# A change to a kernel

A Trainium2 kernel in raw Bass. Each change is traced through the code before it is run; then its result is given, and at the end why.

## The inputs

From the reference program:

~~~python
kernel_name = 'mk_cond_seq_d4_seqx_r4_5c7849'
~~~

The reference program's inputs, by name, type and shape:

~~~text
x: float32 [16, 256, 256]
cond_1024: float32 [16, 256]
mask_BxSxSx11_ik0: int32 [16, 256, 256, 11]
L0_cond_Wm: float32 [256, 1536]
L0_cond_bm: float32 [1536]
L0_cond_Lam_re: float32 [64]
L0_cond_Lam_im: float32 [64]
L0_cond_B_re: float32 [64, 256]
L0_cond_B_im: float32 [64, 256]
L0_cond_C_re: float32 [256, 64]
L0_cond_C_im: float32 [256, 64]
L0_cond_D_diag: float32 [256]
L0_cond_log_step: float32 [64]
L0_cond_Wc: float32 [256, 512]
L0_cond_bc: float32 [512]
L0_cond_W1: float32 [256, 1024]
L0_cond_b1: float32 [1024]
L0_cond_W2: float32 [1024, 256]
L0_cond_b2: float32 [256]
L1_cond_W_self: float32 [256, 512]
L1_cond_b_self: float32 [256]
L1_cond_w_bias: float32 [11]
L1_cond_b_bias: float32 []
L1_cond_Wq: float32 [2, 256, 256]
L1_cond_bq: float32 [2, 256]
L1_cond_Wk: float32 [2, 256, 256]
L1_cond_bk: float32 [2, 256]
L1_cond_Wout: float32 [2, 16, 16, 256]
L1_cond_bout: float32 [2, 256]
L2_cond_ada_w: float32 [256, 1536]
L2_cond_ada_b: float32 [1536]
L2_cond_ssm_w1: float32 [256, 256]
L2_cond_ssm_b1: float32 [256]
L2_cond_ssm_w2: float32 [256, 256]
L2_cond_ssm_b2: float32 [256]
L2_cond_ff_w1: float32 [256, 512]
L2_cond_ff_b1: float32 [512]
L2_cond_ff_w2: float32 [512, 256]
L2_cond_ff_b2: float32 [256]
L3_cond_norm1_w: float32 [256]
L3_cond_film1_w: float32 [256, 512]
L3_cond_film1_b: float32 [512]
L3_cond_q_w: float32 [256, 256]
L3_cond_q_b: float32 [256]
L3_cond_k_w: float32 [256, 256]
L3_cond_k_b: float32 [256]
L3_cond_v_w: float32 [256, 256]
L3_cond_v_b: float32 [256]
L3_cond_proj_w: float32 [256, 256]
L3_cond_proj_b: float32 [256]
L3_cond_norm2_w: float32 [256]
L3_cond_film2_w: float32 [256, 512]
L3_cond_film2_b: float32 [512]
L3_cond_mlp_w1: float32 [256, 1024]
L3_cond_mlp_b1: float32 [1024]
L3_cond_mlp_w2: float32 [1024, 256]
L3_cond_mlp_b2: float32 [256]
~~~

## The kernel

This version passes the check below. Parts that the changes do not touch are left out, as marked.

~~~python
from contextlib import ExitStack
import numpy as np
import concourse.bass as bass
from concourse import mybir
ALU = mybir.AluOpType
# ... lines 6 to 11 stand in the diff
B = 16
NTOK = 256
T = NTOK // P
D = 256
K = D // P
STATES = 64
HEADS, DH, NONGT, LABELS = 16, 16, 20, 11
HPC = 4
# ... lines 20 to 31 left out
MOD = {name: K * n for n, name in enumerate(MOD0 + MOD2 + MOD3)}
NMOD = K * len(MOD)
NMOD0, NMOD2, NMOD3 = K * len(MOD0), K * len(MOD2), K * len(MOD3)
# ... lines 35 to 41 left out
for _name, _n in [("bout0", D), ("bout1", D), ("proj_b", D), ("mlp_b2", D), ("w_bias", LABELS), ("b_bias", 1)]:
    ROWS[_name] = sum(n for _, n in ROWS.values()), _n
NROWS = sum(n for _, n in ROWS.values())
BIASED = ["ff0", "ssm", "ff2"]
GATES = ["s5", "ff0", "ssm", "ff2"]
MLPS = {
    "ff0": (1024, ACT.Gelu_apprx_tanh, "layer", 1e-5),
    "ssm": (256, ACT.Gelu, "layer", 1e-6),
# ... lines 50 to 55 stand in the diff
FIRST, TURNS = 3, 5
LAST = FIRST + 2 * TURNS
def build_program(nc, A, out):
    with ExitStack() as ctx:
        def sb(name, shape, dt=F32):
            return ctx.enter_context(nc.sbuf_tensor(name, shape, dt))
        def sem(name):
            return ctx.enter_context(nc.semaphore(name))
        PS = [ctx.enter_context(nc.psum_tensor(f"bank{i}", [P, 512], F32)) for i in range(8)]
# ... lines 65 to 68 left out
        cols = sb("cols", [P, NCOLS])
        rows = sb("rows", [P, NROWS])
        mod = sb("mod", [P, NMOD, B])
        MS = sb("MS", [P, len(NORMED), K, B])
        MH = sb("MH", [P, len(NORMED), K, B])
        one_ff = sb("one_ff", [P, K, B])
# ... lines 75 to 83 stand in the diff
        cosT = sb("cosT", [P, NTOK])
        sinT = sb("sinT", [P, NTOK])
        decay = sb("decay", [P, NTOK])
# ... lines 87 to 94 stand in the diff
        w_att = sb("w_att", [P, K, 4 * D])
        w_vp = sb("w_vp", [P, K, D])
        att_row = sb("att_row", [P, D])
        bout = sb("bout", [P, D])
        stats = sb("stats", [P, 2, T, 6])
        mv = sb("mv", [P, 2, 6, T])
# ... lines 101 to 103 left out
        xn = sb("xn", [P, 2, T, D])
        hT = sb("hT", [P, 2, K, NTOK])
        gT = sb("gT", [P, 2, 8, NTOK])
        upd = sb("upd", [P, 2, T, D])
        gates = sb("gates", [P, 2, 2, D])
        exT = sb("exT", [P, 2, T, NTOK])
# ... lines 110 to 119 stand in the diff
        zc = gT[:, :, 4, :]
        zs = gT[:, :, 5, :]
# ... lines 122 to 130 stand in the diff
        lab = carve(4 * NONGT)
        cbias = [carve(4 * NONGT).rearrange("p (d t m) -> p d t m", d=2, t=T) for _ in range(2)]
        sfA = carve(K * NTOK).rearrange("p (k n) -> p k n", k=K)
        sfT = [exT[:, i, :, :] for i in range(2)]
        kvrep = carve(K * HPC * NONGT).rearrange("p (k h m) -> p k h m", k=K, h=HPC)
        KB = [carve(4 * HPK * NONGT).rearrange("p (g h m) -> p g h m", g=4, h=HPK) for _ in range(2)]
        VB = [carve(2 * D)[0:HPC * NONGT, :].rearrange("p (d n) -> p d n", d=2) for _ in range(2)]
        sco = [carve(2 * HEADS * NONGT).rearrange("p (g m) -> p g m", m=NONGT) for _ in range(T)]
        prb = [carve(2 * HEADS * NONGT).rearrange("p (g m) -> p g m", m=NONGT) for _ in range(T)]
# ... lines 140 to 146 stand in the diff
        head_mask = sb("head_mask", [P, HPK, NONGT])
        v_mask = sb("v_mask", [HPC * NONGT, HPC, DH])
        qT = gT[:, :, 0:2, :]
        kT = gT[:, :, 2:4, :]
        vp = gT[:, :, 4:6, :]
        ex = gT[:, :, 6:8, :]
        amax = sb("amax", [P, 2, T])
# ... lines 154 to 166 stand in the diff
        act_setup = sem("act_setup")
        silu_ready = sem("silu_ready")
        mod0_psum = sem("mod0_psum")
        mod0_ready = sem("mod0_ready")
        s5_in_ready = sem("s5_in_ready")
        s5_inT_psum = sem("s5_inT_psum")
        s5_ready = sem("s5_ready")
        mod23_psum = sem("mod23_psum")
        gates0_ready = sem("gates0_ready")
        gates2_ready = sem("gates2_ready")
        gates_stored = sem("gates_stored")
        gates2_stored = sem("gates2_stored")
        stored = sem("stored")
        S = {}
        for n in ORDER:
# ... lines 182 to 190 left out
            S[n] = {k: sem(f"{n}_{k}") for k in names}
        gate_loaded = [sem(f"gate_loaded_{i}") for i in range(2)]
        adj_loaded = [sem(f"adj_loaded_{i}") for i in range(2)]
        stats_done, aggr_done, var_ready, rstd_ready, xn_ready = (
            sem(k) for k in ("stats_done", "aggr_done", "var_ready", "rstd_ready", "xn_ready"))
        for n in ("s5", "ff3"):
            S[n]["upd_ready"] = S[n]["out_read"]
        S["att"]["x_ready"] = S["att"]["out_read"]
# ... lines 199 to 208 stand in the diff
        ws_psum = sem("ws_psum")
        ws_ready = sem("ws_ready")
        block = ctx.enter_context(nc.Block())
        def prev(n):
            return S[ORDER[ORDER.index(n) - 1]]
        def wait_x(eng, n, b):
            if n == "s5":
                if isinstance(b, int) and b < 2:
                    eng.wait_ge(L["x0"], 16)
                else:
                    eng.wait_ge(L["x"], 16 * (B // 2 - 1))
            else:
                eng.wait_ge(prev(n)["x_ready"], b + 1)
        def steps(eng, one):
            for b in range(FIRST):
                one(b, b % 2)
            with eng.Fori(0, TURNS) as i:
                for j in range(2):
                    one(i * 2 + (FIRST + j), (FIRST + j) % 2)
            for b in range(LAST, B):
                one(b, b % 2)
        def hid_bank(banks, par, j):
            return j if banks == 4 else banks * par + j
        def loads(b, par):
# ... lines 233 to 242 stand in the diff
                sp.dma_start(dst, src).then_inc(s, 16)
# ... lines 244 to 266 stand in the diff
                        sp.wait_ge(S[n]["x_ready"], b - 1)
# ... lines 268 to 273 stand in the diff
              .then_inc(gates_stored, 16)
            sp.wait_ge(gates_stored, 16)
            load_gate("s5", 0)
            sp.wait_ge(gates2_ready, 1)
            sp.dma_start(gate_dram[:, 4 * D:8 * D], gate_rows[:, 2:4, :, :].rearrange("b g a d -> b (g a d)"))\
              .then_inc(gates2_stored, 16)
            def load_adj(b, par):
                if after(b, 2):
# ... lines 282 to 300 stand in the diff
                if isinstance(b, int):
                    sp.dma_start(ov[:, 2 * b:2 * b + 2, :], X[:, 2 * b:2 * b + 2, :]).then_inc(stored, 16)
                else:
                    sp.dma_start(ov[:, bass.ds(b * 2, 2), :], X[:, bass.ds(b * 2, 2), :]).then_inc(stored, 16)
            steps(sp, store)
            sp.wait_ge(stored, 16 * B)
        @block.gpsimd
        def _(pool):
# ... lines 309 to 317 left out
            pool.affine_select(out=head_mask[:, :, :], in_=head_mask[:, :, :], compare_op=ALU.is_ge, fill=0.0, base=0,
                               pattern=[[-DH, HPK], [0, NONGT]], channel_multiplier=1).then_inc(const_step, 1)
            pool.affine_select(out=v_mask[:, :, :], in_=v_mask[:, :, :], compare_op=ALU.is_ge, fill=0.0, base=0,
                               pattern=[[-NONGT, HPC], [0, DH]], channel_multiplier=1).then_inc(const_step, 1)
# ... lines 322 to 337 left out
            def s5_step(b, par):
                pool.wait_ge(s5["bu_ready"], 2 * (b + 1))
                pool.tensor_tensor(wrot[:, par, :], bu[:, par, 0, :], bu[:, par, 1, :], ALU.add)\
                    .then_inc(s5["rot_ready"], 1)
                pool.wait_ge(s5["scan_ready"], b + 1)
# ... lines 343 to 358 stand in the diff
                        gat_step(b, par)
                steps(pool, one)
                if follow:
                    begin(follow)
                if n in BIASED:
                    add_bias(n, B - 1, (B - 1) % 2)
            def gat_shift(b, t):
                pool.wait_ge(ga["smax_done"], T * b + (t + 1))
                pool.tensor_tensor(sco[t], sco[t], smax[t].unsqueeze(2).broadcast_to([P, 2 * HEADS, NONGT]),
                                   ALU.subtract).then_inc(ga["s_shifted"], 1)
            def gat_weights(b, t):
                pool.wait_ge(ga["srec_done"], T * b + (t + 1))
                pool.tensor_tensor(prb[t], prb[t], srec[t].unsqueeze(2).broadcast_to([P, 2 * HEADS, NONGT]),
                                   ALU.mult).then_inc(ga["w_ready"], 1)
# ... lines 373 to 381 left out
        def _(act):
            act.wait_ge(L["small"], 16 * 5)
            act.activation(sc[:, 0:1], col("log_step"), ACT.Exp).then_inc(act_setup, 1)
            act.wait_ge(setup_step, 1)
            act.activation(sc[:, 2:3], sc[:, 1:2], ACT.Exp).then_inc(act_setup, 1)
            act.activation(sig[:, :, :], cond[:, :, :], ACT.Exp, scale=-1.0).then_inc(silu_ready, 1)
# ... lines 388 to 390 left out
            def modulate(n, b, par):
                s, j = S[n], NORMED.index(n)
                act.wait_ge(s["xT_psum"], b + 1)
                if after(b, 2):
                    act.wait_ge(s5["bu_psum"], b - 1)
                for k in range(K):
# ... lines 397 to 405 stand in the diff
                    act.wait_ge(s["hid_psum"], b * banks + (j + 1))
                    bank = PS[2 + hid_bank(banks, par, j)]
                    for i in range(2):
# ... lines 409 to 414 stand in the diff
                    act.wait_ge(prev("gat")["xT_psum"], B)
                if after(b, 2):
                    act.wait_ge(S["gat"]["xT_psum"], b - 1)
                    act.wait_ge(ga["nz_ready"], b - 1)
                for t in range(T):
                    act.activation(xn[:, par, t, :], X[:, bass.ds(b * 2 + t, 1), :].rearrange("p o d -> p (o d)"),
                                   ACT.Copy, accum_out=rsum[:, par, t:t + 1]).then_inc(ga["xs_ready"], 1)
            def gat_xT(b, par):
                act.wait_ge(S["gat"]["xT_psum"], b + 1)
                if after(b, 2):
                    act.wait_ge(ga["sf_psum"], b - 1)
                act.activation(hT[:, par, :, :].rearrange("p k n -> p (k n)"), PS[0][:, :], ACT.Copy)\
                    .then_inc(S["gat"]["hT_ready"], 1)
            def gat_self(b, par):
# ... lines 429 to 431 left out
                for k in range(K):
                    act.activation(sfA[:, k, :], PS[2][:, k * NTOK:(k + 1) * NTOK], ACT.Identity,
                                   bias=col("b_self", k)).then_inc(ga["sfA_ready"], 1)
            def gat_q(b, par):
                if after(b, 2):
                    act.wait_ge(ga["s_psum"], T * (b - 1))
                for d in range(2):
                    act.wait_ge(ga["q_psum"], 2 * b + (d + 1))
                    for k in range(K):
                        act.activation(QT[par][:, d, k, :], PS[3 - d][:, k * NTOK:(k + 1) * NTOK], ACT.Identity,
                                       bias=col("bq", 2 * d + k)).then_inc(ga["q_ready"], 1)
            def gat_exp(b, par, t):
                act.wait_ge(ga["s_shifted"], T * b + (t + 1))
                if after(b, 1):
                    act.wait_ge(ga["wT_psum"], 4 * b)
                act.activation(prb[t], sco[t], ACT.Exp).then_inc(ga["exp_done"], 1)
            def gat_wT(b, par, t):
                if after(b, 1) and t == 0:
                    act.wait_ge(S["gat"]["out_psum"], b)
                for d in range(2):
                    act.wait_ge(ga["wT_psum"], 4 * b + (2 * t + d + 1))
                    act.activation(wT[0:HPC * NONGT, t, d, :], PS[7 - 7 * d][0:HPC * NONGT, :], ACT.Copy)\
                        .then_inc(ga["wT_ready"], 1)
            def att_qk(b, par):
                for m, (ready, psum, dst, bank, bias) in enumerate(
                        ((at["q_ready"], at["q_psum"], qT, PS[2], "q_b"), (at["k_ready"], at["k_psum"], kT, PS[3], "k_b"))):
                    act.wait_ge(psum, b + 1)
                    if after(b, 2) and m == 0:
                        act.wait_ge(at["s_psum"], b - 1)
                    for k in range(K):
                        act.activation(dst[:, par, k, :], bank[:, k * NTOK:(k + 1) * NTOK], ACT.Identity,
                                       bias=col(bias, k)).then_inc(ready, 1)
            def att_exp(b, par):
                act.wait_ge(at["nmax_done"], b + 1)
                if after(b, 2):
                    act.wait_ge(at["exT_psum"], b - 1)
                    act.wait_ge(at["arec_done"], b - 1)
                for t in range(T):
                    act.activation(ex[:, par, t, :], PS[4][:, t * NTOK:(t + 1) * NTOK], ACT.Exp,
                                   bias=nmax[:, par, t:t + 1], scale=D ** -0.5, accum_out=asum[:, par, t:t + 1])\
                        .then_inc(at["exp_done"], 1)
            def begin(n):
# ... lines 474 to 481 stand in the diff
            def phase(n, follow):
                if n == "gat":
                    gat_xT(1, 1)
                    gat_copy(2, 0)
                    gat_self(0, 0)
                    gat_q(0, 0)
                if n == "att":
                    att_qk(0, 0)
# ... lines 490 to 497 stand in the diff
                        if before_end(b, 2):
                            gat_xT(b + 2, par)
                        gat_exp(b, par, 0)
                        gat_exp(b, par, 1)
                        if before_end(b, 1):
                            gat_q(b + 1, 1 - par)
                        if before_end(b, 3):
# ... lines 505 to 518 left out
        def _(pe):
# ... lines 520 to 531 left out
            pe.wait_ge(L["small"], 16 * 5)
            pe.wait_ge(L["wmod0"], 16)
# ... lines 534 to 540 left out
            def transposes(n, b, par):
                s = S[n]
                if n == "gat":
                    pe.wait_ge(ga["xs_ready"], T * (b + 1))
                    bank = PS[0]
                    if after(b, 1):
                        pe.wait_ge(s["hT_ready"], b)
                    if after(b, 3):
                        pe.wait_ge(ga["wT_ready"], 4 * (b - 2))
                else:
                    pe.wait_ge(xn_ready, T * (nth(n, b) + 1))
                    bank = PS[par]
                    if n == "att" and after(b, 2):
                        pe.wait_ge(at["exT_ready"], b - 1)
                    if prev(n) is S["gat"] and not after(b, 1):
                        pe.wait_ge(ga["wT_ready"], 4 * B)
# ... lines 557 to 560 left out
                tr.then_inc(s["xT_psum"], 1)
            def gat_zero_rows(b, par):
                pe.wait_ge(ga["nz_ready"], b + 1)
# ... lines 564 to 568 left out
                mm.then_inc(ga["nz_psum"], 1)
# ... lines 570 to 575 left out
            def s5_in_mm(b, par):
                s = S["s5"]
                pe.wait_ge(s["hT_ready"], K * (b + 1))
                if after(b, 2):
                    pe.wait_ge(s5["bu_ready"], 2 * (b - 1))
                bank = out_bank("s5", b, par)
# ... lines 582 to 588 left out
            def s5_out_mm(b, par):
                bank = PS[6 + par]
                pe.wait_ge(s5["zc_ready"], b + 1)
                pe.wait_ge(s5["zs_ready"], b + 1)
                for t in range(T):
                    tok = slice(t * P, (t + 1) * P)
                    pe.matmul(bank[:, t * D:(t + 1) * D], zc[:, par, tok], s5_out[:, 0, :], start=False, stop=False,
                              skip_group_check=True)
                    mm = pe.matmul(bank[:, t * D:(t + 1) * D], zs[:, par, tok], s5_out[:, 1, :], start=False,
# ... lines 598 to 624 stand in the diff
                pe.wait_ge(S["gat"]["hT_ready"], b + 1)
                if after(b, 1):
                    pe.wait_ge(ga["q_ready"], 4 * b)
                for m in range(K):
                    group(PS[2][:, m * NTOK:(m + 1) * NTOK],
                          [(w_gat[:, k, m * P:(m + 1) * P], hT[:, par, k, :]) for k in range(K)],
# ... lines 631 to 669 left out
            def gat_wT(b, par, t):
                pe.wait_ge(ga["w_ready"], T * b + (t + 1))
                for d in range(2):
                    bank = PS[7 - 7 * d]
                    if t:
                        pe.wait_ge(ga["wT_ready"], 4 * b + (2 * t + d - 1))
                    elif not d:
                        if after(b, 1):
                            pe.wait_ge(ga["wT_ready"], 4 * b)
                        else:
                            pe.wait_ge(prev("gat")["out_read"], B)
                    elif before_end(b, 2):
                        pe.wait_ge(S["gat"]["hT_ready"], b + 3)
# ... lines 683 to 686 left out
                    tr.then_inc(ga["wT_psum"], 1)
            def gat_out(b, par):
                if after(b, 1):
                    pe.wait_ge(S["gat"]["out_read"], b)
# ... lines 691 to 715 left out
            def att_v(b, par):
                if after(b, 1):
                    pe.wait_ge(at["v_ready"], b)
# ... lines 719 to 724 left out
            def att_scores(b, par):
                pe.wait_ge(at["q_ready"], K * (b + 1))
                pe.wait_ge(at["k_ready"], K * (b + 1))
                if after(b, 1):
                    pe.wait_ge(at["exp_done"], T * b)
# ... lines 730 to 733 left out
            def att_exT(b, par):
                pe.wait_ge(at["exp_done"], T * (b + 1))
# ... lines 736 to 739 left out
                tr.then_inc(at["exT_psum"], 1)
            def att_out(b, par):
                bank = out_bank("att", b, par)
                pe.wait_ge(at["v_ready"], b + 1)
                pe.wait_ge(at["exT_ready"], b + 1)
# ... lines 745 to 748 left out
            def setup23():
                pe.wait_ge(L["wmod23"], 16)
# ... lines 751 to 755 left out
                pe.wait_ge(L["w_gat"], 32)
# ... lines 757 to 765 left out
            def setup_vp():
                pe.wait_ge(L["w_att"], 16)
# ... lines 768 to 771 left out
                           for k in range(K)])
                group(PS[5][:, 0:D], [(col("v_b", k).broadcast_to([P, P]), w_att[:, k, 3 * D:4 * D]) for k in range(K)],
                      ws_psum)
            def begin(n):
                transposes(n, 0, 0)
            def phase(n, follow):
# ... lines 778 to 784 stand in the diff
                    transposes(n, 1, 1)
                    gat_zero_rows(0, 0)
                    gat_self(0, 0)
                    gat_q(0, 0, 0)
                    gat_q(0, 0, 1)
# ... lines 790 to 853 left out
        def _(dve):
# ... lines 855 to 952 left out
            def mods23():
                dve.wait_ge(mod23_psum, 2)
# ... lines 955 to 979 left out
            def statistics(n, b, par):
# ... lines 981 to 988 left out
                dve.tensor_tensor(dif, mean_e, mean_o, ALU.subtract).then_inc(aggr_done, 1)
# ... lines 990 to 1003 left out
            def normalise(n, b, par):
                s, kind = S[n], NORMS[n][0]
                dve.wait_ge(rstd_ready, nth(n, b) + 1)
                if after(b, 2):
                    dve.wait_ge(s["xT_psum"], b - 1)
                for t in range(T):
                    xb = X[:, bass.ds(b * 2 + t, 1), :].rearrange("p o d -> p (o d)")
                    r = rstd[:, par, t:t + 1]
                    if kind == "rms":
                        ins = ts(xn[:, par, t, :], xb, r)
                    else:
                        ins = ts(xn[:, par, t, :], xb, mv[:, par, 0, t:t + 1], r, ALU.subtract, ALU.mult)
                    ins.then_inc(xn_ready, 1)
            def modulate(n, b, par):
                s, j = S[n], NORMED.index(n)
# ... lines 1019 to 1025 stand in the diff
                    ts(hT[:, par, k, :], PS[par][:, k * NTOK:(k + 1) * NTOK], MS[:, j, k, bass.ds(b, 1)],
                       MH[:, j, k, bass.ds(b, 1)], ALU.mult, ALU.add).then_inc(s["hT_ready"], 1)
            def gate(n, b, par):
                s = S[n]
                dve.wait_ge(s["out_psum"], b + 1)
                if n in GATES:
                    dve.wait_ge(gate_loaded[par], loads(b, par) + 8 * B * GATES.index(n))
# ... lines 1033 to 1050 left out
            def s5_scan(b, par):
                dve.wait_ge(s5["rot_ready"], b + 1)
                if after(b, 2):
                    dve.wait_ge(s5["zc_ready"], b - 1)
                    dve.wait_ge(S["s5"]["out_psum"], b - 1)
# ... lines 1056 to 1059 left out
            def gat_nz(b, par):
                dve.wait_ge(ga["xs_ready"], T * (b + 1))
                if after(b, 2):
                    dve.wait_ge(ga["nz_psum"], b - 1)
                ts(nz[:, par, :], rsum[:, par, :], 0.0, None, ALU.not_equal).then_inc(ga["nz_ready"], 1)
            def gat_labels(b, par):
                dve.wait_ge(adj_loaded[par], loads(b, par))
                wb = row("w_bias").unsqueeze(1).broadcast_to([P, 4 * NONGT, LABELS])
                dve.tensor_tensor(adj_w, adj[par], wb, ALU.mult).then_inc(ga["adj_w"], 1)
                dve.tensor_reduce(cnt, adj[par], AX.X, ALU.add).then_inc(ga["adj_used"], 1)
                dve.wait_ge(ga["adj_w"], b + 1)
                dve.tensor_reduce(lab, adj_w, AX.X, ALU.add).then_inc(ga["lab"], 1)
                dve.wait_ge(ga["adj_used"], b + 1)
                ts(pen, cnt, 0.0, NEG, ALU.is_le, ALU.mult).then_inc(ga["pen"], 1)
                dve.wait_ge(ga["lab"], b + 1)
                dve.wait_ge(ga["pen"], b + 1)
                stt(cbias[par].rearrange("p d t m -> p (d t m)"), lab, row("b_bias"), pen, ALU.add, ALU.add)\
                    .then_inc(ga["cb"], 1)
            def gat_sfT(b, par):
                dve.wait_ge(ga["sfA_ready"], K * (b + 1))
                dve.wait_ge(ga["nz_psum"], b + 1)
                if after(b, 2):
                    dve.wait_ge(S["gat"]["out_psum"], b - 1)
# ... lines 1083 to 1098 left out
            def gat_VB(b, par):
# ... lines 1100 to 1102 left out
                M = HPC * NONGT
# ... lines 1104 to 1107 left out
            def gat_bias(b, par, t):
# ... lines 1109 to 1112 left out
                for d in range(2):
                    ins = dve.tensor_tensor(
# ... lines 1115 to 1122 left out
                dve.tensor_reduce(ssum[t], prb[t], AX.X, ALU.add).then_inc(ga["ssum_done"], 1)
                dve.wait_ge(ga["ssum_done"], T * b + (t + 1))
                dve.reciprocal(srec[t], ssum[t]).then_inc(ga["srec_done"], 1)
            def gat_residual(b, par):
                dve.wait_ge(S["gat"]["out_psum"], b + 1)
                o = PS[6][:, :].rearrange("p (t d) -> p t d", t=T)
                dve.tensor_tensor(upd[:, par, :, :], o, bout[:, :].unsqueeze(1).broadcast_to([P, T, D]), ALU.add)\
                   .then_inc(S["gat"]["out_read"], 1)
                dve.wait_ge(S["gat"]["out_read"], b + 1)
                xb = X[:, bass.ds(b * 2, 2), :]
                stt(xb, upd[:, par, :, :], 0.0, xb, ALU.max, ALU.add).then_inc(S["gat"]["x_ready"], 1)
            def att_max(b, par):
                dve.wait_ge(at["s_psum"], b + 1)
                dve.tensor_reduce(amax[:, par, :], PS[4][:, :].rearrange("p (t m) -> p t m", t=T), AX.X, ALU.max)\
                   .then_inc(at["amax_done"], 1)
                dve.wait_ge(at["amax_done"], b + 1)
                if after(b, 2):
                    dve.wait_ge(at["exp_done"], T * (b - 1))
                ts(nmax[:, par, :], amax[:, par, :], -(D ** -0.5)).then_inc(at["nmax_done"], 1)
            def att_v(b, par):
                dve.wait_ge(at["v_psum"], b + 1)
                if after(b, 2):
                    dve.wait_ge(S["att"]["out_psum"], b - 1)
                dve.tensor_copy(vp[:, par, :, :].rearrange("p t d -> p (t d)"), PS[5][:, :]).then_inc(at["v_ready"], 1)
            def att_exT(b, par):
                dve.wait_ge(at["exT_psum"], b + 1)
                if after(b, 2):
                    dve.wait_ge(S["att"]["out_psum"], b - 1)
                dve.tensor_copy(exT[:, par, :, :].rearrange("p m n -> p (m n)"), PS[par][:, :])\
                   .then_inc(at["exT_ready"], 1)
                dve.wait_ge(at["exp_done"], T * (b + 1))
                dve.reciprocal(arec[:, par, :], asum[:, par, :]).then_inc(at["arec_done"], 1)
            def att_residual(b, par):
                xb = X[:, bass.ds(b * 2, 2), :]
                dve.tensor_tensor(xb, xb, att_row[:, :].unsqueeze(1).broadcast_to([P, T, D]), ALU.add)\
                   .then_inc(at["row_added"], 1)
                dve.wait_ge(S["att"]["out_psum"], b + 1)
                dve.wait_ge(at["arec_done"], b + 1)
                dve.wait_ge(at["row_added"], b + 1)
                for t in range(T):
                    xt = X[:, bass.ds(b * 2 + t, 1), :].rearrange("p o d -> p (o d)")
                    ins = stt(xt, PS[6 + par][:, t * D:(t + 1) * D], arec[:, par, t:t + 1], xt, ALU.mult, ALU.add)
                ins.then_inc(S["att"]["out_read"], 1)
# ... lines 1166 to 1175 left out
            def phase(n, follow):
# ... lines 1177 to 1184 left out
                def one(b, par):
                    more = before_end(b, 1)
                    if n in NORMS and before_end(b, 2):
                        statistics(n, b + 2, par)
                    if n in ("s5", *MLPS) and after(b, 2):
                        add_upd(n, b - 2, par)
                    if n == "s5":
# ... lines 1192 to 1197 stand in the diff
                        att_max(b, par)
                        att_exT(b, par)
                        if more:
                            att_v(b + 1, 1 - par)
                    if n in NORMS and before_end(b, 2):
                        normalise(n, b + 2, par)
# ... lines 1204 to 1251 left out
def lay_out(inputs):
    g = {k: np.asarray(v) for k, v in inputs.items()}
    def tiles(w):
        return np.ascontiguousarray(w.reshape(-1, P, w.shape[1]).transpose(1, 0, 2))
# ... lines 1256 to 1260 left out
    a["wmod0"] = tiles(np.concatenate([g["L0_cond_Wm"], g["L0_cond_Wc"]], 1))
    a["wmod23"] = tiles(np.concatenate([g["L2_cond_ada_w"], g["L3_cond_film1_w"], g["L3_cond_film2_w"]], 1))
# ... lines 1263 to 1275 left out
    a["cols"] = np.ascontiguousarray(np.concatenate([parts[n] for n in COLS], 1))
    bout = g["L1_cond_bout"].reshape(2, D)
    a["rows"] = np.concatenate([bout[0], bout[1], g["L3_cond_proj_b"], g["L3_cond_mlp_b2"], g["L1_cond_w_bias"],
                                g["L1_cond_b_bias"].reshape(1)])
    bias = {n: mod_bias[MOD[n] * P:MOD[n] * P + D] for n in ("gate_a", "gate_ff", "gate_msa", "gate_mlp")}
    a["gate_bias"] = np.concatenate(list(bias.values()))
# ... lines 1282 to 1290 stand in the diff
                                       *(w.T for w in wo)], 1))
    a["w_qpart"] = tiles(w_self[D:])
    a["w_att"] = tiles(np.concatenate([g["L3_cond_q_w"], g["L3_cond_k_w"], g["L3_cond_v_w"].T, g["L3_cond_proj_w"]], 1))
    m = g["mask_BxSxSx11_ik0"]
    d0 = m[:, :, :NONGT].reshape(B, T, P, NONGT, LABELS)
    d1 = m[:, :NONGT].transpose(0, 2, 1, 3).reshape(B, T, P, NONGT, LABELS)
    a["adj"] = np.ascontiguousarray(np.stack([d0, d1], 1).transpose(0, 3, 1, 2, 4, 5)).reshape(B, P, -1)
# ... lines 1298 to 1311 left out
~~~

## The check

Each version is built for the chip and then run in the instruction-level simulator with its race detector on. The run must end, and the outputs must be finite and agree with the reference within bounds. A version can fail by a data race, a semaphore race, a deadlock, NaN or inf, wrong values, a read of memory that it has not written, or a refusal by the build. The simulator fills memory that was never written with NaN and refuses most reads of bytes that still belong to an earlier tile. The race detector takes semaphore waits and drains, with what follows from them, as order. Queue order serves between TensorE's matmuls and transposes, except in the row-tile case below; on another engine it does not order a compute instruction's write after an earlier compute instruction's read, whatever the distance. It also counts as data races, when nothing orders them, two engines on one PSUM bank and 32-partition quadrant, reads included; two matmuls from different row tiles of one tiling mode into one bank and quadrant; and two Pool instructions in which different Q7 cores both read or both write the same 16 partitions, the cores being counted from each operand's start partition. A wait on an engine's compute instruction covers its earlier compute instructions. Most reads of SBUF or PSUM bytes last written under another tensor's name are refused, padding included.

## Change 1, to the kernel above

~~~diff
--- before.py
+++ after.py
@@ -6,6 +6,7 @@
 ACT = mybir.ActivationFunctionType
 AX = mybir.AxisListType
 F32 = mybir.dt.float32
+F32R = mybir.dt.float32r
 BF16 = mybir.dt.bfloat16
 I32 = mybir.dt.int32
 P = 128
@@ -50,6 +51,10 @@
     "ff2": (512, ACT.Gelu_apprx_tanh, "layer", 1e-6),
     "ff3": (1024, ACT.Gelu, "rms", 1e-6),
 }
+BANKS = {n: v[0] // P // 2 for n, v in MLPS.items()}
+PIECE = 1024
+WEIGHT_AT = {"ff0": 0, "ssm": 0, "ff2": MLPS["ssm"][0] * 2 * K, "ff3": 0}
+PIECES = {"ff0": 4, "ssm": 7, "ff2": 7, "ff3": 11}
 NORMS = {"s5": ("layer", 1e-5), "att": ("rms", 1e-6), **{n: v[2:] for n, v in MLPS.items()}}
 ORDER = ["s5", "ff0", "gat", "ssm", "ff2", "att", "ff3"]
 NORMED = [n for n in ORDER if n in NORMS]
@@ -75,9 +80,6 @@
         ident = sb("ident", [P, P])
         ident_b = sb("ident_b", [P, P], BF16)
         half_neg = sb("half_neg", [P, T])
-        arena = sb("arena", [P, K * NMOD * P])
-        wmod0 = arena[:, 0:K * NMOD0 * P].rearrange("p (k n) -> p k n", k=K)
-        wmod23 = arena[:, K * NMOD0 * P:].rearrange("p (k n) -> p k n", k=K)
         s5_inT = sb("s5_inT", [P, 2, K, P])
         s5_out = sb("s5_out", [P, 2, D])
         s5_diag = sb("s5_diag", [P, K, P])
@@ -87,8 +89,7 @@
         rot = sb("rot", [P, 2, P])
         sc = sb("sc", [P, 40])
         sign = sb("sign", [P, 1])
-        W1 = {n: sb(f"{n}_w1", [P, K, MLPS[n][0]]) for n in MLPS}
-        W2 = {n: sb(f"{n}_w2", [P, MLPS[n][0] // P, D]) for n in MLPS}
+        w_raw = sb("w_raw", [P, 2, PIECE])
         w_gat = sb("w_gat", [P, K, 7 * D])
         w_qpart = sb("w_qpart", [P, K, D])
         qpart = sb("qpart", [P, K, B])
@@ -110,10 +111,36 @@
         s5_bc = upd[:, :, :, :].rearrange("p a t d -> p (a t) d")
         s5_in = exT[:, 0, :, :]
         s5_tmp = exT[:, 1, :, :]
-        ff3_w1 = W1["ff3"][0:B, :, :].rearrange("b k n -> b (k n)")
-        gate_bias = ff3_w1[:, 0:4 * D].rearrange("b (g d) -> b g d", d=D)
-        out_bias = ff3_w1[:, 4 * D:7 * D].rearrange("b (g d) -> b g d", d=D)
-        gate_rows = W2["ff3"][0:B, :, :].rearrange("b (g a) d -> b g a d", a=2)
+        NW = 2 * K * MLPS["ff0"][0]
+        G_COLS, H_COLS = 2 * 8 * NTOK, 2 * K * NTOK
+        rooms = (nc.sbuf_usable_end - 8 * (NW + G_COLS + H_COLS)) // 64 * 64
+        top = [rooms]
+        def place(name, shape, dt, at):
+            return nc.alloc_sbuf_tensor_at(name, shape, dt, offset=at)
+        def new_room(n):
+            top[0] += 4 * n
+            return top[0] - 4 * n
+        weight_room, split_room, input_room = new_room(2 * NW), new_room(2 * G_COLS), new_room(2 * H_COLS)
+        wmod0 = place("wmod0", [P, K, NMOD0 * P], F32, weight_room)
+        w_hi = place("w_hi", [P, NW], F32R, weight_room)
+        w_lo = place("w_lo", [P, NW], F32R, weight_room + 4 * NW)
+        g_hi = place("g_hi", [P, 2, 8, NTOK], F32R, split_room)
+        g_lo = place("g_lo", [P, 2, 8, NTOK], F32R, split_room + 4 * G_COLS)
+        wmod23 = place("wmod23", [P, K, (NMOD2 + NMOD3) * P], F32, split_room)
+        bias_at = split_room + 4 * K * (NMOD2 + NMOD3) * P
+        gate_bias = place("gate_bias", [B, 4, D], F32, bias_at)
+        out_bias = place("out_bias", [B, 3, D], F32, bias_at + 4 * 4 * D)
+        assert bias_at + 4 * 7 * D <= input_room
+        arena = place("arena", [P, 2 * G_COLS], F32, split_room)
+        h_hi = place("h_hi", [P, 2, K, NTOK], F32R, input_room)
+        h_lo = place("h_lo", [P, 2, K, NTOK], F32R, input_room + 4 * H_COLS)
+        gate_rows = place("gate_rows", [B, 4, 2, D], F32, input_room)
+        def w1(part, n, k, m):
+            a = WEIGHT_AT[n] + k * MLPS[n][0] + m * P
+            return part[:, a:a + P]
+        def w2(part, n, m):
+            a = WEIGHT_AT[n] + K * MLPS[n][0] + m * D
+            return part[:, a:a + D]
         bu = gT[:, :, 0:2, :]
         wrot = gT[:, :, 2, :]
         zst = gT[:, :, 3, :]
@@ -122,9 +149,10 @@
         room = [0]
         def carve(n):
             room[0] += n
-            assert room[0] <= K * NMOD * P
+            assert room[0] <= 2 * G_COLS
             return arena[:, room[0] - n:room[0]]
-        adj = [carve(4 * NONGT * LABELS).bitcast(I32).rearrange("p (g l) -> p g l", l=LABELS) for _ in range(2)]
+        adj = [sb(f"adj{i}", [P, 4 * NONGT, LABELS], I32)[:, :, :] for i in range(2)]
+        rsum = sb("rsum", [P, 2, T])
         adj_w = carve(4 * NONGT * LABELS).rearrange("p (g l) -> p g l", l=LABELS)
         cnt = carve(4 * NONGT)
         pen = carve(4 * NONGT)
@@ -140,7 +168,6 @@
         smax = [carve(2 * HEADS) for _ in range(T)]
         ssum = [carve(2 * HEADS) for _ in range(T)]
         srec = [carve(2 * HEADS) for _ in range(T)]
-        rsum = carve(2 * T).rearrange("p (a t) -> p a t", a=2)
         QT = [gT[:, i, 0:4, :].rearrange("p (d k) n -> p d k n", d=2) for i in range(2)]
         wT = gT[:, :, 4:8, :].rearrange("p a (c2 c) n -> p a c2 (c n)", c2=2)
         nz = sb("nz", [P, 2, T], BF16)
@@ -154,13 +181,17 @@
         nmax = sb("nmax", [P, 2, T])
         asum = sb("asum", [P, 2, T])
         arec = sb("arec", [P, 2, T])
+        assert nc.sbuf_base <= rooms
         gate_dram = nc.dram_tensor("gate_dram", (B, len(GATES) * 2 * D), F32, kind="Internal").ap()
         def col(name, n=0):
             return cols[:, COLS[name][0] + n:COLS[name][0] + n + 1]
         def row(name):
             return rows[:, ROWS[name][0]:ROWS[name][0] + ROWS[name][1]]
         L = {n: sem(f"loaded_{n}") for n in ("small", "x0", "x", "wmod0", "s5", "wmod23", "w_gat", "w_att")}
-        LW = {n: sem(f"loaded_{n}") for n in MLPS}
+        piece_loaded = [sem(f"piece_loaded_{i}") for i in range(2)]
+        w_hi_ready, w_lo_ready = sem("w_hi_ready"), sem("w_lo_ready")
+        h_hi_ready, h_lo_ready, g_hi_ready, g_lo_ready = (
+            sem(k) for k in ("h_hi_ready", "h_lo_ready", "g_hi_ready", "g_lo_ready"))
         consts_done = sem("consts_done")
         const_step = sem("const_step")
         setup_step = sem("setup_step")
@@ -199,10 +230,10 @@
         s5 = {k: sem(f"s5_{k}") for k in
                                 ("bu_psum", "bu_ready", "rot_ready", "scan_ready", "zs_ready", "zc_ready")}
         ga = {k: sem(f"gat_{k}") for k in
-                                ("adj_used", "adj_w", "lab", "cnt", "pen", "cb", "xs_ready", "nz_ready", "nz_psum",
+                                ("adj_used", "adj_w", "lab", "pen", "cb", "xs_ready", "nz_ready", "nz_psum",
                                  "sf_psum", "sfA_ready", "sfT_ready", "kvrep_ready", "q_psum", "q_ready", "k_psum",
                                  "KB_ready", "v_psum", "VB_ready", "s_psum", "s_biased", "smax_done", "s_shifted",
-                                 "exp_done", "ssum_done", "srec_done", "w_ready", "wT_psum", "wT_ready", "bias_done")}
+                                 "exp_done", "ssum_done", "srec_done", "w_ready", "wT_psum", "wT_ready")}
         at = {k: sem(f"att_{k}") for k in
                                 ("q_psum", "q_ready", "k_psum", "k_ready", "v_psum", "v_ready", "s_psum", "amax_done",
                                  "nmax_done", "exp_done", "arec_done", "exT_psum", "exT_ready", "row_added")}
@@ -233,10 +264,26 @@
             return (b - par) * 8 + 16
         def nth(n, b):
             return b + B * NORMED.index(n)
+        def mth(n, b):
+            return b + B * list(MLPS).index(n)
+        def hidden_count(n, b, j=0):
+            earlier = list(MLPS)[:list(MLPS).index(n)]
+            return b * BANKS[n] + (j + B * sum(BANKS[e] for e in earlier))
         def after(b, lag):
             return not isinstance(b, int) or b >= lag
         def before_end(b, ahead):
             return not isinstance(b, int) or b + ahead < B
+        def piece_at(i):
+            return PIECE * (i - max([0] + [c for c in PIECES.values() if c <= i]))
+        def pieces_at(n, b):
+            at = {"s5": {1: [0], 2: [1], LAST: [2], LAST + 1: [3]}, "gat": {0: [4], 1: [5], 2: [6]},
+                  "att": {1: [7], 2: [8], LAST: [9], LAST + 1: [10]}}
+            return at[n][b] if isinstance(b, int) and n in at and b in at[n] else []
+        def hidden_lo(eng, n, b, par):
+            for j in range(BANKS[n]):
+                eng.wait_ge(g_hi_ready, 2 * hidden_count(n, b, j + 1))
+                eng.tensor_tensor(g_lo[:, par, 2 * j:2 * j + 2, :], gT[:, par, 2 * j:2 * j + 2, :],
+                                  g_hi[:, par, 2 * j:2 * j + 2, :], ALU.subtract).then_inc(g_lo_ready, 1)
         @block.sync
         def _(sp):
             def load(dst, src, s):
@@ -244,23 +291,24 @@
             load(cols[:, :], A["cols"], L["small"])
             load(cond[:, :, :], A["cond"], L["small"])
             load(rows[:, :], A["rows"].partition_broadcast(P), L["small"])
-            load(ff3_w1[:, 0:4 * D], A["gate_bias"].partition_broadcast(B), L["small"])
-            load(ff3_w1[:, 4 * D:7 * D], A["out_bias"].partition_broadcast(B), L["small"])
+            load(gate_bias[:, :, :].rearrange("b g d -> b (g d)"), A["gate_bias"].partition_broadcast(B), L["small"])
+            load(out_bias[:, :, :].rearrange("b g d -> b (g d)"), A["out_bias"].partition_broadcast(B), L["small"])
             load(s5_bc[:, :, :], A["s5_bc"], L["s5"])
             xv = A["x"].rearrange("b (t p) d -> p (b t) d", p=P)
             load(X[:, 0:4, :], xv[:, 0:4, :], L["x0"])
-            load(wmod0, A["wmod0"], L["wmod0"])
+            load(wmod0[:, :, :], A["wmod0"], L["wmod0"])
             for c in range(1, B // 2):
                 load(X[:, 4 * c:4 * c + 4, :], xv[:, 4 * c:4 * c + 4, :], L["x"])
-            load(wmod23, A["wmod23"], L["wmod23"])
+            def load_piece(i):
+                if i >= 2:
+                    sp.wait_ge(w_lo_ready, i - 1)
+                load(w_raw[:, i % 2, :], A["w_mlp"][:, i * PIECE:(i + 1) * PIECE], piece_loaded[i % 2])
+            load_piece(0)
+            load_piece(1)
+            load(wmod23[:, :, :], A["wmod23"], L["wmod23"])
             load(w_gat[:, :, :], A["w_gat"], L["w_gat"])
             load(w_qpart[:, :, :], A["w_qpart"], L["w_gat"])
             load(w_att[:, :, :], A["w_att"], L["w_att"])
-            load(W1["ff0"][:, :, :], A["ff0_w1"], LW["ff0"])
-            load(W2["ff0"][:, :, :], A["ff0_w2"], LW["ff0"])
-            for n in ("ssm", "ff2"):
-                load(W1[n][:, :, :], A[f"{n}_w1"], LW[n])
-                load(W2[n][:, :, :], A[f"{n}_w2"], LW[n])
             def load_gate(n, g):
                 def one(b, par):
                     if after(b, 2):
@@ -268,6 +316,9 @@
                     src = gate_dram[bass.ds(b, 1), 2 * D * g:2 * D * (g + 1)]
                     sp.dma_start(gates[:, par, :, :].rearrange("p a d -> p (a d)"),
                                  src.broadcast_to([P, 2 * D])).then_inc(gate_loaded[par], 16)
+                    if n == "s5" and isinstance(b, int) and b == FIRST - 1:
+                        load_piece(2)
+                        load_piece(3)
                 steps(sp, one)
             sp.wait_ge(gates0_ready, 1)
             sp.dma_start(gate_dram[:, 0:4 * D], gate_rows[:, 0:2, :, :].rearrange("b g a d -> b (g a d)"))\
@@ -282,19 +333,26 @@
                     sp.wait_ge(ga["adj_used"], b - 1)
                 src = A["adj"][b] if isinstance(b, int) else A["adj"][bass.ds(b, 1)].rearrange("o p n -> (o p) n")
                 sp.dma_start(adj[par].rearrange("p g l -> p (g l)"), src).then_inc(adj_loaded[par], 16)
-            sp.wait_ge(mod23_psum, 2)
             load_adj(0, 0)
             load_adj(1, 1)
             sp.wait_ge(S["s5"]["x_ready"], B)
+            load_piece(4)
+            load_piece(5)
             load_gate("ff0", 1)
-            steps(sp, lambda b, par: load_adj(b, par) if after(b, 2) else None)
-            sp.wait_ge(gates2_stored, 16)
-            load(W1["ff3"][:, :, :], A["ff3_w1"], LW["ff3"])
-            load(W2["ff3"][:, :, :], A["ff3_w2"], LW["ff3"])
+            def gat_loads(b, par):
+                if after(b, 2):
+                    load_adj(b, par)
+                if isinstance(b, int) and b == FIRST - 1:
+                    load_piece(6)
+            steps(sp, gat_loads)
+            load_piece(7)
+            load_piece(8)
             sp.wait_ge(S["ff0"]["x_ready"], B)
             load_gate("ssm", 2)
             sp.wait_ge(S["ssm"]["x_ready"], B)
             load_gate("ff2", 3)
+            load_piece(9)
+            load_piece(10)
             ov = out.rearrange("b (t p) d -> p (b t) d", p=P)
             def store(b, par):
                 sp.wait_ge(S["ff3"]["x_ready"], b + 1)
@@ -343,16 +401,34 @@
                 if after(b, 2):
                     pool.wait_ge(S["s5"]["out_psum"], b - 1)
                 pool.tensor_tensor(zc[:, par, :], zst[:, par, :], cosT[:, :], ALU.mult).then_inc(s5["zc_ready"], 1)
+            def piece_lo(i):
+                a = piece_at(i)
+                pool.wait_ge(w_hi_ready, i + 1)
+                pool.tensor_tensor(w_lo[:, a:a + PIECE], w_raw[:, i % 2, :], w_hi[:, a:a + PIECE], ALU.subtract)\
+                    .then_inc(w_lo_ready, 1)
+            def input_lo(n, b, par):
+                pool.wait_ge(h_hi_ready, mth(n, b) + 1)
+                pool.tensor_tensor(h_lo[:, par, :, :], hT[:, par, :, :], h_hi[:, par, :, :], ALU.subtract)\
+                    .then_inc(h_lo_ready, 1)
             def begin(n):
                 if n in NORMS:
                     inv_std(n, 0, 0)
                     inv_std(n, 1, 1)
+                if n in MLPS:
+                    input_lo(n, 0, 0)
             def phase(n, follow):
                 def one(b, par):
                     if n in NORMS and before_end(b, 2):
                         inv_std(n, b + 2, par)
                     if n == "s5":
                         s5_step(b, par)
+                    if n in MLPS:
+                        if n != "ff2":
+                            hidden_lo(pool, n, b, par)
+                        if before_end(b, 1):
+                            input_lo(n, b + 1, 1 - par)
+                    for i in pieces_at(n, b):
+                        piece_lo(i)
                     if n in BIASED and after(b, 1):
                         add_bias(n, b - 1, 1 - par)
                     if n == "gat":
@@ -397,9 +473,23 @@
                     act.activation(hT[:, par, k, :], PS[par][:, k * NTOK:(k + 1) * NTOK], ACT.Identity,
                                    bias=MH[:, j, k, bass.ds(b, 1)], scale=MS[:, j, k, bass.ds(b, 1)])\
                         .then_inc(s["hT_ready"], 1)
+            def input_hi(n, b, par):
+                act.wait_ge(S[n]["hT_ready"], K * (b + 1))
+                if n == "ff0" and not after(b, 2):
+                    act.wait_ge(gates2_stored, 16)
+                if after(b, 2):
+                    act.wait_ge(S[n]["hid_psum"], (b - 1) * BANKS[n])
+                act.activation(h_hi[:, par, :, :], hT[:, par, :, :], ACT.Copy).then_inc(h_hi_ready, 1)
+            def piece_hi(i):
+                a = piece_at(i)
+                act.wait_ge(piece_loaded[i % 2], 16 * (i // 2 + 1))
+                for n, follow in (("ff0", "ssm"), ("ff2", "ff3")):
+                    if PIECES[n] <= i < PIECES[follow]:
+                        act.wait_ge(S[n]["out_psum"], B)
+                act.activation(w_hi[:, a:a + PIECE], w_raw[:, i % 2, :], ACT.Copy).then_inc(w_hi_ready, 1)
             def hidden(n, b, par):
                 s, (H, fn, _, _) = S[n], MLPS[n]
-                banks = H // P // 2
+                banks = BANKS[n]
                 if after(b, 2):
                     act.wait_ge(s["out_psum"], b - 1)
                 for j in range(banks):
@@ -409,6 +499,8 @@
                         m = 2 * j + i
                         act.activation(gT[:, par, m, :], bank[:, i * NTOK:(i + 1) * NTOK], fn,
                                        bias=col(f"{n}_b1", m)).then_inc(s["hid_ready"], 1)
+                        act.activation(g_hi[:, par, m, :], bank[:, i * NTOK:(i + 1) * NTOK], fn,
+                                       bias=col(f"{n}_b1", m)).then_inc(g_hi_ready, 1)
             def gat_copy(b, par):
                 wait_x(act, "gat", b)
                 if not after(b, 2):
@@ -474,8 +566,9 @@
                 if n == "s5":
                     act.wait_ge(mod0_ready, 1)
                     modulate(n, 0, 0)
+                if n in MLPS:
+                    input_hi(n, 0, 0)
                 if n == "gat":
-                    act.wait_ge(mod23_psum, 2)
                     gat_copy(0, 0)
                     gat_copy(1, 1)
                     gat_xT(0, 0)
@@ -490,8 +583,12 @@
                 def one(b, par):
                     if n == "s5" and before_end(b, 1):
                         modulate(n, b + 1, 1 - par)
+                    for i in pieces_at(n, b):
+                        piece_hi(i)
                     if n in MLPS:
                         hidden(n, b, par)
+                        if before_end(b, 1):
+                            input_hi(n, b + 1, 1 - par)
                     if n == "gat":
                         if before_end(b, 1):
                             gat_self(b + 1, 1 - par)
@@ -598,27 +695,28 @@
                                    stop=True, skip_group_check=True)
                 mm.then_inc(S["s5"]["out_psum"], 1)
             def up(n, b, par):
-                s, H = S[n], MLPS[n][0]
-                banks = H // P // 2
-                pe.wait_ge(s["hT_ready"], K * (b + 1))
+                s, banks = S[n], BANKS[n]
+                pe.wait_ge(h_lo_ready, mth(n, b) + 1)
                 for j in range(banks):
                     if banks == 4 and after(b, 1):
-                        pe.wait_ge(s["hid_ready"], (b - 1) * 2 * banks + 2 * (j + 1))
+                        pe.wait_ge(g_hi_ready, 2 * hidden_count(n, b - 1, j + 1))
                     if banks < 4 and after(b, 2) and j == 0:
-                        pe.wait_ge(s["hid_ready"], (b - 1) * 2 * banks)
+                        pe.wait_ge(g_hi_ready, 2 * hidden_count(n, b - 1))
                     for i in range(2):
                         m = 2 * j + i
                         group(PS[2 + hid_bank(banks, par, j)][:, i * NTOK:(i + 1) * NTOK],
-                              [(W1[n][:, k, m * P:(m + 1) * P], hT[:, par, k, :]) for k in range(K)],
+                              [(w1(w, n, k, m), h[:, par, k, :]) for k in range(K)
+                               for w, h in ((w_lo, h_hi), (w_hi, h_hi), (w_hi, h_lo))],
                               s["hid_psum"] if i else None)
             def down(n, b, par):
                 s, H = S[n], MLPS[n][0]
                 M = H // P
                 bank = out_bank(n, b, par)
-                pe.wait_ge(s["hid_ready"], M * (b + 1))
+                pe.wait_ge(g_lo_ready, hidden_count(n, b + 1))
                 for t in range(T):
                     group(bank[:, t * D:(t + 1) * D],
-                          [(gT[:, par, m, t * P:(t + 1) * P], W2[n][:, m, :]) for m in range(M)],
+                          [(g[:, par, m, t * P:(t + 1) * P], w2(w, n, m)) for m in range(M)
+                           for g, w in ((g_lo, w_hi), (g_hi, w_hi), (g_hi, w_lo))],
                           s["out_psum"] if t == T - 1 else None)
             WG = {name: slice(i * D, (i + 1) * D) for i, name in enumerate(("self", "q0", "q1", "k0", "k1"))}
             def gat_self(b, par):
@@ -778,7 +876,7 @@
                 if n == "s5":
                     pe.wait_ge(s5_ready, 1)
                 if n in MLPS:
-                    pe.wait_ge(LW[n], 32)
+                    pe.wait_ge(w_lo_ready, PIECES[n])
                 if n == "ff0":
                     pe.wait_ge(ws_ready, 2)
                 if n == "gat":
@@ -1019,7 +1117,7 @@
                 dve.wait_ge(s["xT_psum"], b + 1)
                 if after(b, 2):
                     if n in MLPS:
-                        dve.wait_ge(s["hid_psum"], (b - 1) * (MLPS[n][0] // P // 2))
+                        dve.wait_ge(s["hid_psum"], (b - 1) * BANKS[n])
                     else:
                         dve.wait_ge(at["v_psum"], b - 1)
                 for k in range(K):
@@ -1192,6 +1290,8 @@
                         s5_rotate(b, par)
                     if n in MLPS and more:
                         modulate(n, b + 1, 1 - par)
+                    if n == "ff2":
+                        hidden_lo(dve, n, b, par)
                     if n == "att":
                         if more:
                             modulate(n, b + 1, 1 - par)
@@ -1282,9 +1382,9 @@
     a["out_bias"] = np.concatenate([g["L0_cond_b2"], g["L2_cond_ssm_b2"], g["L2_cond_ff_b2"]])
     br, bi, cr, ci = g["L0_cond_B_re"], g["L0_cond_B_im"], g["L0_cond_C_re"].T, g["L0_cond_C_im"].T
     a["s5_bc"] = np.ascontiguousarray(np.stack([np.concatenate(v) for v in ((br, bi), (bi, br), (cr, ci), (ci, cr))], 1))
-    for n, w1, w2 in (("ff0", "L0_cond_W1", "L0_cond_W2"), ("ssm", "L2_cond_ssm_w1", "L2_cond_ssm_w2"),
-                      ("ff2", "L2_cond_ff_w1", "L2_cond_ff_w2"), ("ff3", "L3_cond_mlp_w1", "L3_cond_mlp_w2")):
-        a[f"{n}_w1"], a[f"{n}_w2"] = tiles(g[w1]), tiles(g[w2])
+    a["w_mlp"] = np.concatenate([tiles(g[n]).reshape(P, -1) for n in (
+        "L0_cond_W1", "L0_cond_W2", "L2_cond_ssm_w1", "L2_cond_ssm_w2", "L2_cond_ff_w1", "L2_cond_ff_w2",
+        "L3_cond_mlp_w1", "L3_cond_mlp_w2")], 1)
     w_self = g["L1_cond_W_self"].T
     wo = g["L1_cond_Wout"].reshape(2, D, D)
     a["w_gat"] = tiles(np.concatenate([w_self[:D], *(w.T for w in g["L1_cond_Wq"]), *(w.T for w in g["L1_cond_Wk"]),
~~~

### Trace

1. The hunks in order.
- `F32R`, `BANKS` (4, 1, 2, 4), `PIECE`, `WEIGHT_AT`, `PIECES` added.
- Old `arena`, `W1`, `W2` removed; `w_raw` [P,2,1024] added.
- Three placed rooms: `weight_room` (`wmod0`, `w_hi`, `w_lo`), `split_room` (`g_hi`, `g_lo`, `wmod23`, `gate_bias`, `out_bias`, `arena`), `input_room` (`h_hi`, `h_lo`, `gate_rows`); helpers `w1`, `w2`.
- `adj` and `rsum` leave the arena for their own tensors.
- `LW` replaced by `piece_loaded`, `w_hi_ready`, `w_lo_ready` and four h/g semaphores; `cnt` and `bias_done` semaphores dropped.
- Helpers `mth`, `hidden_count`, `piece_at`, `pieces_at`, `hidden_lo`.
- SP: `load_piece` 0 to 10; both `mod23_psum` and `gates2_stored` waits removed.
- Pool: `piece_lo`, `input_lo`, `hidden_lo`.
- ACT: `input_hi`, `piece_hi`, second activation into `g_hi`; `mod23_psum` wait removed.
- PE: `up`, `down` use three products; phase waits `w_lo_ready`.
- DVE: `hidden_lo` for ff2. Host: `w_mlp`.

2. Space. NW = 2·2·1024 = 4096, G_COLS = 4096, H_COLS = 1024. The rooms take 8·9216 = 73728 B. Removed: W1 and W2 at 2·2816·2·4 = 45056 B, plus the old arena of K·NMOD·P words. Added outside the rooms: `w_raw` 8192 B, `adj` 2·880·4 = 7040 B, `rsum` 2·2·4 = 16 B. MOD0, MOD2, MOD3 and several tensors are left out, so the total for `assert nc.sbuf_base <= rooms` cannot be formed.

3. Carving. With HPK = 128/16 = 8: adj_w 880, cnt/pen/lab 240, cbias 160, sfA 512, kvrep 160, KB 1280, VB 1024, sco 1280, prb 1280, smax/ssum/srec 192. The sum is 7008 ≤ 8192, so the assert holds. `arena` words 0 to 4095 alias `g_hi`, 4096 to 7007 alias `g_lo`.

4. Pieces. `w_mlp` is 4096 + 1024 + 2048 + 4096 = 11·1024. `piece_at`: 0..3 give 0..3072; 4 gives 0; 5, 6 give 1024, 2048; 7..10 give 0..3072. `WEIGHT_AT["ff2"]` = 256·2·2 = 1024, matching pieces 5 and 6. `w2` for ff0 ends at 2048 + 8·256 = 4096. The layout is consistent.

5. Is `w_raw` reused safely? `sp.wait_ge(w_lo_ready, i - 1)` covers `piece_lo(i-2)`, which itself waited `w_hi_ready` ≥ i−1, so both readers are done and only one DMA per `piece_loaded` slot is in flight. Deadlock? Pieces 2, 3 are issued after gate 2 of s5 and need `piece_lo(0)`, `piece_lo(1)` at Pool steps 1 and 2. These need `s5_step(2)` and ACT steps 1 and 2, none needing gate 3. Piece 6 needs `piece_lo(4)` at gat step 0. Pieces 9, 10 need `piece_lo(7)`, `piece_lo(8)` at att steps 1 and 2 and are wanted only at step 13. No cycle.

6. Does `piece_hi(0)` overwrite `wmod0` too early? ACT ran `act.wait_ge(mod0_ready, 1)` in `begin("s5")`. The DVE producer of that count is left out; ACT also waited `xT_psum` for b = 2 in `modulate`, a PE instruction after the `wmod0` matmuls if the printed PE order holds. Pieces 4 to 6 wait `S["ff0"]["out_psum"]` ≥ 16; 7 to 10 wait ff2's. The last `down` follows every `up` on TensorE, whose matmuls complete in program order according to the Trainium skill, "TensorE: Matmul & The Clock Gate". The `w_lo` writes follow through `w_hi_ready`.

7. The input room. `input_hi("ff0", 0)` and b = 1 wait `gates2_stored`; that DMA was issued after SP's `gates_stored` wait, so both of SP's DMAs that read `gate_rows` are finished. For b ≥ 2, `hid_psum` ≥ (b−1)·BANKS closes `up(b-2)`'s reads of `h_hi` and `h_lo`, and `up(b-2)` waited `h_lo_ready`, covering Pool's read. Is `hT` rewritten under `input_hi` or `input_lo`? DVE `modulate(b)` waits the same `hid_psum` count, which follows `h_lo_ready`. In gat, `gat_xT` follows `hidden(15)`, which waited `hid_psum` 64. Across phases, `input_hi(n, 0)` follows the previous MLP's `hidden(15)` likewise.

8. `g_hi`, `g_lo` against `wmod23` and the biases. `hidden("ff0", 0)` comes after ACT's `gates2_stored` wait, which follows `gates2_ready` and `mods23`'s `mod23_psum` wait. That orders the `wmod23` matmuls. The DVE lines reading `gate_bias` and `out_bias` are left out; those tensors feed `gate_rows`, whose readiness `gates2_ready` announces.

9. Counts. ff0, b = 0, j = 0: `hidden_lo` waits `g_hi_ready` 2, which covers the earlier `gT` writes on ACT too. b = 15, j = 3: 2·64 = 128 = 16·8. ssm starts at 2·(0+1+64) = 130. `down("ff0", 0)` waits `g_lo_ready` 4; ff2, b = 0 waits 2 + 80 = 82. `up` b = 1, j = 0 waits `g_hi_ready` 2, the later reader of that bank. `up("ssm", 2)` waits 2·(1+64) = 130: `hidden(0)` is done, freeing bank 2. `hidden(b)` waits `out_psum` ≥ b−1, which follows `g_lo_ready`, so overwriting `gT`, `g_hi`, `g_lo` is ordered.

10. Is `g_lo_ready` ambiguous with two incrementing engines? Pool supplies 1..80, DVE 81..112, Pool 113..176. DVE's first increment needs `g_hi_ready` 162, which follows `up("ff2", 0)`, queued on PE behind `down("ssm", 15)` and its wait for 80. Pool's ff3 increments follow `down("ff2", 15)` and 112 in the same way. One meaning per count.

11. Arena against the g tensors at the gat boundaries. The first arena write is `gat_labels(0)` on DVE, into `adj_w` (words 0..879, `g_hi[:,0]`). It must follow `down("ff0", 14)`; `cbias`, `sfA` and `kvrep` also fall in parity 0 (below 2048) up to word 1952, KB and VB reach parity 1. The DVE schedule placing `gat_labels` is left out; `gate(n, 15)` waits `out_psum` 16 and the printed `phase` runs it inside ff0's steps. ACT's `gat_self(0)` follows `sf_psum`, a PE instruction after all ff0 `down`s. What `begin("gat")` writes on ACT, `xn`, `rsum`, `hT`, lies outside the room, which is why the removed `mod23_psum` waits are no longer needed; `adj` likewise. On the way out, `hidden("ssm", 0)` follows `up("ssm", 0)`, behind every gat matmul, which followed the DVE and Pool arena work through `w_ready`. Every carved view is written under `arena` before its read in each step.

12. Removed `gates2_stored` wait on SP. `load_gate("ssm", 2)` reads `gate_dram[:, 4D:]`. It follows `S["ff0"]["x_ready"]` ≥ 16, which descends from `input_hi`'s wait on that semaphore. Ordered.

13. Legality. The DMAs land in fp32 `w_raw`, avoiding the cast that the Trainium skill, "DMA: Bandwidth & Descriptors", requires GpSimd for with a float32r destination. Both matmul operands are float32r. Pool operands are all SBUF from partition 0. Whether ScalarE and Pool may write float32r, the Trainium skill does not say. Numerically hi + lo equals the fp32 value and only lo·lo is dropped.

14. Weighing. No printed line yields a certain fault. The open points are the space assert, float32r outputs and the unprinted DVE position of the first arena write. The riskiest printed new access is `input_hi` writing `h_hi` over `gate_rows`, closed by `act.wait_ge(gates2_stored, 16)`. The forecast is a pass, with a data race at the ff0 to gat boundary as the likeliest alternative.

Verdict before the run: it passes the check (chance of passing: 62 in 100).

### Result

The version passed the check.

## Why change 1 passed

A near version failed with a data race:

~~~text
PsumBankConflict: PSUM bank conflict (core 0): DVE READ(bank0) and the earlier Activation READ(bank0) both use PSUM bank 0, partitions 0-31, and nothing orders them: the earlier instruction is Activation instruction #43 and engine DVE is only synchronized with Activation instructions through #41.
Prior Instruction I-1243 : ACT Activation out=[dt.float32r@h_hi_58_set+256:[[1024, 128], [1, 256]]] in=[dt.float32@bank0_set+256:[[512, 128], [1, 256]], dt.float32@MH_set+48:[[192, 128], [1, 1]], dt.float32@MS_set+48:[[192, 128], [1, 1]], 0] func=ActivationFunctionType.Identity  update:S[h_hi_ready]++1
[cut]
~~~

From that version to this one:

~~~diff
--- before.py
+++ after.py
@@ -408,5 +408,4 @@
                     .then_inc(w_lo_ready, 1)
             def input_lo(n, b, par):
-                pool.wait_ge(S[n]["hT_ready"], K * (b + 1))
                 pool.wait_ge(h_hi_ready, mth(n, b) + 1)
                 pool.tensor_tensor(h_lo[:, par, :, :], hT[:, par, :, :], h_hi[:, par, :, :], ALU.subtract)\
@@ -476,14 +475,10 @@
                         .then_inc(s["hT_ready"], 1)
             def input_hi(n, b, par):
-                j = NORMED.index(n)
-                act.wait_ge(S[n]["xT_psum"], b + 1)
+                act.wait_ge(S[n]["hT_ready"], K * (b + 1))
                 if n == "ff0" and not after(b, 2):
                     act.wait_ge(gates2_stored, 16)
                 if after(b, 2):
                     act.wait_ge(S[n]["hid_psum"], (b - 1) * BANKS[n])
-                for k in range(K):
-                    ins = act.activation(h_hi[:, par, k, :], PS[par][:, k * NTOK:(k + 1) * NTOK], ACT.Identity,
-                                         bias=MH[:, j, k, bass.ds(b, 1)], scale=MS[:, j, k, bass.ds(b, 1)])
-                ins.then_inc(h_hi_ready, 1)
+                act.activation(h_hi[:, par, :, :], hT[:, par, :, :], ACT.Copy).then_inc(h_hi_ready, 1)
             def piece_hi(i):
                 a = piece_at(i)
~~~

The most exposed new access is the source of `h_hi`. DVE's `modulate` reads `PS[par]` after `dve.wait_ge(s["xT_psum"], b + 1)`. In the near version, ACT's `input_hi` read the same bank after the same `xT_psum` wait, with no wait between the two readers.

The message fixes the ACT side. `MH` holds 6·2·16 = 192 elements per partition, and offset 48 = 1·32 + 1·16 + 0 gives ff0, k = 1, b = 0, which matches `h_hi` +256 and `bank0` +256. The DVE instruction is cut from the message; it is likely `modulate("ff0", 0, 0)`.

The rule comes from the check, and the Trainium skill, "PSUM — Partial Sum Buffer", agrees: two engines on one bank and quadrant collide, reads against reads and disjoint columns included, and colliding readers mostly get wrong data.

The passing version removes the second reader. `act.activation(h_hi[:, par, :, :], hT[:, par, :, :], ACT.Copy)` reads SBUF, after `act.wait_ge(S[n]["hT_ready"], K * (b + 1))` covers both DVE writes. Pool's `input_lo` inherits that order through `h_hi_ready`. The added `g_hi` activation does read PSUM, but on the engine that already read that bank, and `up` now waits on `g_hi_ready`. A chip run of the float32r outputs: not run.

The trace in hindsight. One clause of step 11 is false: no printed line of `phase` calls `gate`, so the printed code does not show it inside ff0's steps. Step 5 is off by one for piece 10, which is wanted at step 14 (`LAST + 1`). Steps 5 to 12 carried the forecast, and their counts hold (128, 130, 82; 80, 112, 162), as does step 3's 7008 if HPK is 8. The trace missed the near version's point: step 7 checks rewrites of `hT` but never quotes the `hT_ready` wait or notes that `input_hi` stays off `PS[par]`. Step 3 guessed HPK = 8. Steps 6, 8, 10 and 11 rested on left-out DVE or PE schedule lines; step 13's "hi + lo equals the fp32 value" is unshown, since the lo parts are float32r too. The result settles the space assert, the build's acceptance of float32r outputs and the simulator's ordering of the first `arena` write.

To carry over. When a change derives a second copy of a matmul result on another engine, check whether the new instruction reads the PSUM bank that an existing engine already reads; a shared wait on the producer does not order two readers. Where it reads the evacuated SBUF copy instead, find the wait on the evacuating engine's count.
